# Replacing the full barrier between the layer-1 projection stage and the block-attention stage with finer semaphore waits, with a new scratch layout and a reordered last unit

A Trainium2 kernel in raw Bass, reviewed for correctness before it was run.

## The reference

~~~python
import numpy as np
import jax
import jax.numpy as jnp
def _softmax(x, axis=-1):
    return jax.nn.softmax(x, axis=axis)
def _gelu(x):
    return jax.nn.gelu(x, approximate=True)
def _silu(x):
    return jax.nn.silu(x)
def _sigmoid(x):
    return jax.nn.sigmoid(x)
def _layernorm(x, axis=-1, eps=1e-05):
    m = jnp.mean(x, axis=axis, keepdims=True)
    v = jnp.var(x, axis=axis, keepdims=True)
    return (x - m) / jnp.sqrt(v + eps)
def _scatter_add(tgt, idx, src, axis=0):
    return tgt.at[idx].add(src)
def _segment_sum(src, seg, n):
    return jax.ops.segment_sum(src, seg, n)
kernel_name = 'mk_prb_d2_jaxref_r4_605626'
def setup_inputs(seed: int=0):
    np.random.seed(seed)
    _w = jnp.asarray
    def _L0_attn_setup():
        import math
        import jax, jax.numpy as jnp
        import numpy as np
        N_HEAD = 16
        def _rope_cos_sin(l, head_dim):
            scale = jnp.arange(0, head_dim, 2, dtype=jnp.float32)[:head_dim // 2]
            freqs = 1.0 / 10000.0 ** scale
            angles = jnp.arange(l, dtype=jnp.float32)[:, None] * freqs[None, :]
            return (jnp.cos(angles), jnp.sin(angles))
        def _rope_apply(x, cos, sin):
            b, l, h, hd = x.shape
            xp = x.astype(jnp.float32).reshape(b, l, h, hd // 2, 2)
            xr, xi = (xp[..., 0], xp[..., 1])
            c = cos[None, :, None, :]
            s = sin[None, :, None, :]
            out_r = xr * c - xi * s
            out_i = xr * s + xi * c
            out = jnp.stack([out_r, out_i], axis=-1).reshape(b, l, h, hd)
            return out.astype(x.dtype)
        key = jax.random.key(seed)
        ks = jax.random.split(key, 9)
        b, l, d = (2, 512, 256)
        sc = 1.0 / math.sqrt(d)
        inp = {'x': jax.random.normal(ks[0], (b, l, d), dtype=jnp.float32), 'Wq': jax.random.normal(ks[1], (d, d), dtype=jnp.float32) * sc, 'bq': jnp.zeros((d,), dtype=jnp.float32), 'Wk': jax.random.normal(ks[2], (d, d), dtype=jnp.float32) * sc, 'bk': jnp.zeros((d,), dtype=jnp.float32), 'Wv': jax.random.normal(ks[3], (d, d), dtype=jnp.float32) * sc, 'bv': jnp.zeros((d,), dtype=jnp.float32), 'Wo': jax.random.normal(ks[4], (d, d), dtype=jnp.float32) * sc, 'bo': jnp.zeros((d,), dtype=jnp.float32)}
        return inp
    _L0_attn_in = _L0_attn_setup()
    def _L0_ffn_setup():
        import jax, jax.numpy as jnp
        import numpy as np
        B, T, D, E, H, K = (4, 512, 256, 8, 512, 2)
        key = jax.random.key(seed)
        k0, k1, k2, k3 = jax.random.split(key, 4)
        x = jax.random.normal(k0, (B, T, D), dtype=jnp.float32)
        router_w = jax.random.normal(k1, (E, D), dtype=jnp.float32) * D ** (-0.5)
        w1 = jax.random.normal(k2, (E, D, H), dtype=jnp.float32) * D ** (-0.5)
        w2 = jax.random.normal(k3, (E, H, D), dtype=jnp.float32) * H ** (-0.5)
        return {'x': x, 'router_w': router_w, 'w1': w1, 'w2': w2}
    _L0_ffn_in = _L0_ffn_setup()
    def _L1_attn_setup():
        import jax, jax.numpy as jnp
        import numpy as np
        HEAD = 8
        BLOCK = 64
        D_MODEL = 256
        key = jax.random.key(seed)
        ks = jax.random.split(key, 9)
        d = D_MODEL
        s = 0.02
        return {'src': jax.random.normal(ks[0], (4, 1024, d), dtype=jnp.float32), 'Wq': jax.random.normal(ks[1], (d, d), dtype=jnp.float32) * s, 'bq': jax.random.normal(ks[2], (d,), dtype=jnp.float32) * s, 'Wk': jax.random.normal(ks[3], (d, d), dtype=jnp.float32) * s, 'bk': jax.random.normal(ks[4], (d,), dtype=jnp.float32) * s, 'Wv': jax.random.normal(ks[5], (d, d), dtype=jnp.float32) * s, 'bv': jax.random.normal(ks[6], (d,), dtype=jnp.float32) * s, 'Wo': jax.random.normal(ks[7], (d, d), dtype=jnp.float32) * s, 'bo': jax.random.normal(ks[8], (d,), dtype=jnp.float32) * s}
    _L1_attn_in = _L1_attn_setup()
    def _L1_ffn_setup():
        import jax, jax.numpy as jnp
        import numpy as np
        B, T, C, H, E = (4, 512, 256, 512, 8)
        CAPACITY_FACTOR = 1.0
        key = jax.random.key(seed)
        ks = jax.random.split(key, 5)
        scale = 0.02
        return {'x': jax.random.normal(ks[0], (B, T, C), dtype=jnp.float32), 'Wg': jax.random.normal(ks[1], (E, C), dtype=jnp.float32) * scale, 'W1': jax.random.normal(ks[2], (E, H, C), dtype=jnp.float32) * scale, 'W2': jax.random.normal(ks[3], (E, C, H), dtype=jnp.float32) * scale, 'W3': jax.random.normal(ks[4], (E, H, C), dtype=jnp.float32) * scale}
    _L1_ffn_in = _L1_ffn_setup()
    _d = {'L0_attn_x': _L0_attn_in['x'], 'L0_attn_Wq': _L0_attn_in['Wq'], 'L0_attn_bq': _L0_attn_in['bq'], 'L0_attn_Wk': _L0_attn_in['Wk'], 'L0_attn_bk': _L0_attn_in['bk'], 'L0_attn_Wv': _L0_attn_in['Wv'], 'L0_attn_bv': _L0_attn_in['bv'], 'L0_attn_Wo': _L0_attn_in['Wo'], 'L0_attn_bo': _L0_attn_in['bo'], 'L0_ffn_router_w': _L0_ffn_in['router_w'], 'L0_ffn_w1': _L0_ffn_in['w1'], 'L0_ffn_w2': _L0_ffn_in['w2'], 'L1_attn_Wq': _L1_attn_in['Wq'], 'L1_attn_bq': _L1_attn_in['bq'], 'L1_attn_Wk': _L1_attn_in['Wk'], 'L1_attn_bk': _L1_attn_in['bk'], 'L1_attn_Wv': _L1_attn_in['Wv'], 'L1_attn_bv': _L1_attn_in['bv'], 'L1_attn_Wo': _L1_attn_in['Wo'], 'L1_attn_bo': _L1_attn_in['bo'], 'L1_ffn_Wg': _L1_ffn_in['Wg'], 'L1_ffn_W1': _L1_ffn_in['W1'], 'L1_ffn_W2': _L1_ffn_in['W2'], 'L1_ffn_W3': _L1_ffn_in['W3']}
    _x0 = _d['L0_attn_x']
    _d['L0_attn_x'] = jax.random.normal(jax.random.fold_in(jax.random.key(seed), 1), (2, 2048, 256), dtype=_x0.dtype)
    del _x0
    return _d
def reference(L0_attn_x, L0_attn_Wq, L0_attn_bq, L0_attn_Wk, L0_attn_bk, L0_attn_Wv, L0_attn_bv, L0_attn_Wo, L0_attn_bo, L0_ffn_router_w, L0_ffn_w1, L0_ffn_w2, L1_attn_Wq, L1_attn_bq, L1_attn_Wk, L1_attn_bk, L1_attn_Wv, L1_attn_bv, L1_attn_Wo, L1_attn_bo, L1_ffn_Wg, L1_ffn_W1, L1_ffn_W2, L1_ffn_W3):
    def _L0_attn_ref(x, Wq, bq, Wk, bk, Wv, bv, Wo, bo):
        import math
        import jax, jax.numpy as jnp
        import numpy as np
        N_HEAD = 16
        def _rope_cos_sin(l, head_dim):
            scale = jnp.arange(0, head_dim, 2, dtype=jnp.float32)[:head_dim // 2]
            freqs = 1.0 / 10000.0 ** scale
            angles = jnp.arange(l, dtype=jnp.float32)[:, None] * freqs[None, :]
            return (jnp.cos(angles), jnp.sin(angles))
        def _rope_apply(x, cos, sin):
            b, l, h, hd = x.shape
            xp = x.astype(jnp.float32).reshape(b, l, h, hd // 2, 2)
            xr, xi = (xp[..., 0], xp[..., 1])
            c = cos[None, :, None, :]
            s = sin[None, :, None, :]
            out_r = xr * c - xi * s
            out_i = xr * s + xi * c
            out = jnp.stack([out_r, out_i], axis=-1).reshape(b, l, h, hd)
            return out.astype(x.dtype)
        b, l, d = x.shape
        h = N_HEAD
        hd = d // h
        q = (x @ Wq + bq).reshape(b, l, h, hd)
        k = (x @ Wk + bk).reshape(b, l, h, hd)
        v = (x @ Wv + bv).reshape(b, l, h, hd)
        cos, sin = _rope_cos_sin(l, hd)
        q = _rope_apply(q, cos, sin)
        k = _rope_apply(k, cos, sin)
        score = jnp.einsum('blhd,bmhd->bhlm', q, k) / math.sqrt(hd)
        ctx = jnp.einsum('bhlm,bmhd->blhd', score, v).reshape(b, l, d)
        return ctx @ Wo + bo
    def _L0_ffn_ref(x, router_w, w1, w2):
        import jax, jax.numpy as jnp
        import numpy as np
        B, T, D, E, H, K = (4, 512, 256, 8, 512, 2)
        Bb, Tt, Dd = x.shape
        N = Bb * Tt
        logits = jnp.einsum('btd,ed->bte', x, router_w)
        top_vals, top_idx = jax.lax.top_k(logits, K)
        top_w = jax.nn.softmax(top_vals, axis=-1)
        xf = x.reshape(N, Dd)
        h = jnp.einsum('nd,edh->enh', xf, w1)
        h = jnp.square(jax.nn.relu(h))
        y = jnp.einsum('enh,ehd->end', h, w2)
        idx_f = top_idx.reshape(N, K)
        w_f = top_w.reshape(N, K)
        y_sel = y[idx_f, jnp.arange(N)[:, None]]
        out = jnp.einsum('nk,nkd->nd', w_f, y_sel)
        return out.reshape(Bb, Tt, Dd)
    def _L1_attn_ref(src, Wq, bq, Wk, bk, Wv, bv, Wo, bo):
        import jax, jax.numpy as jnp
        import numpy as np
        HEAD = 8
        BLOCK = 64
        D_MODEL = 256
        B, S, D = src.shape
        H, bs = (HEAD, BLOCK)
        dk = D // H
        nb = S // bs
        q = (src @ Wq + bq).reshape(B, nb, bs, H, dk)
        k = (src @ Wk + bk).reshape(B, nb, bs, H, dk)
        v = (src @ Wv + bv).reshape(B, nb, bs, H, dk)
        scores = jnp.einsum('bnqhd,bnkhd->bhnqk', q, k) * dk ** (-0.5)
        probs = jax.nn.softmax(scores, axis=-1)
        out = jnp.einsum('bhnqk,bnkhd->bnqhd', probs, v).reshape(B, S, D)
        return out @ Wo + bo
    def _L1_ffn_ref(x, Wg, W1, W2, W3):
        import jax, jax.numpy as jnp
        import numpy as np
        B, T, C, H, E = (4, 512, 256, 512, 8)
        CAPACITY_FACTOR = 1.0
        b, t, c = x.shape
        e = Wg.shape[0]
        n = b * t
        capacity = max(1, int(CAPACITY_FACTOR * n / e))
        x_flat = x.reshape(n, c)
        scores = (x_flat @ Wg.T).T
        top_vals, token_idx = jax.lax.top_k(scores, capacity)
        token_w = jax.nn.softmax(top_vals, axis=-1)
        xg = x_flat[token_idx]
        h = jax.nn.silu(jnp.einsum('eic,ehc->eih', xg, W1)) * jnp.einsum('eic,ehc->eih', xg, W3)
        y = jnp.einsum('eih,ech->eic', h, W2) * token_w[..., None]
        out = jnp.zeros_like(x_flat).at[token_idx.reshape(-1)].add(y.reshape(-1, c))
        return out.reshape(b, t, c)
    x = L0_attn_x
    xn = _layernorm(x, axis=-1)
    x = x + _L0_attn_ref(xn, L0_attn_Wq, L0_attn_bq, L0_attn_Wk, L0_attn_bk, L0_attn_Wv, L0_attn_bv, L0_attn_Wo, L0_attn_bo) + _L0_ffn_ref(xn, L0_ffn_router_w, L0_ffn_w1, L0_ffn_w2)
    xn = _layernorm(x, axis=-1)
    x = x + _L1_attn_ref(xn, L1_attn_Wq, L1_attn_bq, L1_attn_Wk, L1_attn_bk, L1_attn_Wv, L1_attn_bv, L1_attn_Wo, L1_attn_bo) + _L1_ffn_ref(xn, L1_ffn_Wg, L1_ffn_W1, L1_ffn_W2, L1_ffn_W3)
    return x
_drawn_inputs = setup_inputs
def setup_inputs(seed=0):
    import zlib
    import numpy as np
    out = dict(_drawn_inputs(seed))
    spreads = {'L0_attn_bq': (0.0, 0.406),
     'L0_attn_bk': (0.0, 0.1),
     'L0_attn_bv': (0.0, 0.1),
     'L0_attn_bo': (0.0, 2.0)}
    factors = {'L0_ffn_router_w': 8.0,
     'L0_ffn_w1': 8.0,
     'L0_ffn_w2': 8.0,
     'L1_attn_Wq': 52.629,
     'L1_attn_bq': 64.0,
     'L1_attn_Wk': 52.345,
     'L1_attn_bk': 64.0,
     'L1_attn_Wv': 50.97,
     'L1_attn_bv': 64.0,
     'L1_attn_Wo': 50.796,
     'L1_attn_bo': 64.0,
     'L1_ffn_Wg': 64.0,
     'L1_ffn_W1': 64.0,
     'L1_ffn_W2': 64.0,
     'L1_ffn_W3': 64.0}
    for name, (base, spread) in spreads.items():
        noise = np.random.default_rng([zlib.crc32(name.encode()), seed]).standard_normal(out[name].shape)
        drawn = base * np.exp(spread * noise) if base else spread * noise
        out[name] = jnp.asarray(drawn.astype(out[name].dtype))
    for name, factor in factors.items():
        out[name] = (out[name] * factor).astype(out[name].dtype)
    return out
~~~

## The kernel before

This version passed the check below.

Parts that the change does not touch are left out, as marked.

~~~python
import concourse.bass as bass
from concourse import mybir
from contextlib import ExitStack
F32 = mybir.dt.float32
BF16 = mybir.dt.bfloat16
F32R = mybir.dt.float32r
I32 = mybir.dt.int32
U32 = mybir.dt.uint32
ALU = mybir.AluOpType
ACT = mybir.ActivationFunctionType
AX = mybir.AxisListType.X
P = 128
N, D = 4096, 256
NB, L = 2, 2048
NT = N // P
BT = L // P
DC = D // P
E, H = 8, 512
HC = H // P
TOPK = 2
NH0, HD0 = 16, 16
JR = HD0 // 2
NH1, DK = 8, 32
BLK = 64
CAP = N // E
ST0 = TOPK * N // P + E - 1
NPR = NT // 2
GT = 2
NG = NT // GT
SPAN = 2 * NT
REG = E * SPAN + E - 1
KVR = 2 * D + E
ROW = D + E
BIG = 8192.0
EPS = 1e-5
ds = bass.ds
RMAX = bass.bass_isa.ReduceOp.max
# ... lines 38 to 41 left out
class Step:
# ... lines 43 to 47 left out
    def at_least(self, k):
        return not isinstance(self.half, int) or self.t >= k
def in_range(s, n):
    return not isinstance(s.half, int) or 0 <= s.t < n
def two_layers(nc, x, wqkv0, bq0, bkv0, wo0, bo0, rw0, w1_0, w2_0,
               wqkv1, bqk1, bv1, wo1, bo1, wg1, w13_1, w2_1, cos_q, sin_q, cos_k, sin_k, out):
    xs0_d = nc.dram_tensor("rows_by_expert", [REG * P, D + 1], F32).ap()
    y0_d = nc.dram_tensor("results_by_choice_and_token", [TOPK * N, D], F32).ap()
    xg1_d = nc.dram_tensor("rows_layer1", [N, ROW], F32).ap()
    x1_d = nc.dram_tensor("x_layer1", [N, D], F32).ap()
    xb1_d = nc.dram_tensor("x1_plus_bias", [N, D], F32).ap()
# ... lines 59 to 61 left out
    with ctx:
        def sb(name, shape, dt=F32):
            return ctx.enter_context(nc.sbuf_tensor(name, shape, dt))
        def sb_twice(name, shape):
            with nc.sbuf_tensor(name, shape, F32) as plain:
                pass
            return plain, sb(name + "_split", shape, F32R)
        def sem(name):
            return ctx.enter_context(nc.semaphore(name))
# ... lines 71 to 156 left out
        EM = NT // 2
        SC = E * NT
# ... lines 159 to 177 left out
        sc_all = tail[:, 0:2 * E * NT].bitcast(F32).rearrange("p (e t) -> p e t", e=E)
        sc_by_h = tail[:, 0:2 * E * NT].bitcast(F32).rearrange("p (q h) -> p h q", h=2)
        e_cmp = tail[:, 2 * E * NT:3 * E * NT]
        used = [0]
        def work(shape, reset=False, split=False):
            if reset:
                used[0] = 0
            n = 1
            for k in shape:
                n *= k
            v = (rws if split else rw)[:, used[0]:used[0] + n]
            used[0] += n
            assert used[0] <= 6912, used[0]
# ... lines 191 to 193 left out
                v = v.rearrange("p (a b c) -> p a b c", a=shape[0], b=shape[1])
            elif len(shape) == 4:
                v = v.rearrange("p (a b c d) -> p a b c d", a=shape[0], b=shape[1], c=shape[2])
            return v
        bank = [ctx.enter_context(nc.psum_tensor(f"bank{i}", [P, 512], F32)) for i in range(4)]
        banks47 = ctx.enter_context(nc.psum_tensor("banks47", [P, 4, 512], F32))
        bank += [banks47[:, i, :] for i in range(4)]
        consts, consts_q, consts_b = sem("consts_loaded"), sem("consts_of_q_loaded"), sem("late_consts_loaded")
        bias_in = sem("bias_loaded")
        made = sem("constants_made")
        w1_in, w2_in = sem("k_tables_and_w1_loaded"), sem("w2_of_experts_loaded")
        stage_end = sem("stage_ended")
        seq = sem("vector_chain")
        pseq = sem("pool_chain")
        def end_stage(eng, n):
            eng.drain().then_inc(stage_end, 1)
            eng.wait_ge(stage_end, 5 * (n - 2))
        block = ctx.enter_context(nc.Block())
        XP, NX = 4, 8
        a_xn = work([NX, 2, D + 1], reset=True)
        a_x = work([XP, 2, D])
        x_in = [sem(f"x_loaded_{i}") for i in range(XP)]
        mom_r, std_r, rs_r, nm_r, xn_r = (sem("moments"), sem("std"), sem("rstd"), sem("mean_rstd"), sem("xn_ready"))
        aT_ps, aT_sb, k_ps, v_ps, v_sb, lg_sb = (sem("xT_in_psum"), sem("xT_ready"), sem("k_in_psum"), sem("v_in_psum"),
                                                 sem("v_ready"), sem("logits_ready"))
        kprod, krot, st_ps = sem("k_products"), sem("k_rotated"), sem("ktv_in_psum")
        bias_r = sem("bias_parts_ready")
        top_m = sem("top_found")
        hotb_r, rank_ps, slot_r = sem("one_hots_ready"), sem("ranks_in_psum"), sem("slots_ready")
        before_r = sem("tokens_before_counted")
        sc0_out = [sem(f"rows_scattered_{i}") for i in range(4)]
        table_r = sem("tile_table_ready")
# ... lines 226 to 232 left out
        XB = 4
        c_xg = work([XB, D], reset=True)
        c_xT = work([2, DC, P])
        c_r = work([2, H])
        c_w1 = rt[:, 0:2 * DC * H].rearrange("p (b c n) -> p b c n", b=2, c=DC)
        c_sq = work([2, H])
        c_y = work([XB, D])
        o = 2 * DC * H
        c_hi = rts[:, o:o + XB * H].rearrange("p (b c n) -> p b c n", b=XB, c=HC)
# ... lines 242 to 246 left out
        NE = NT - 16
        TB = (3, 0)
        QT = 4
        NQ = NT // QT
        Q_BANKS = ((4, 5), (0, 7))
# ... lines 252 to 255 left out
        QE = 6
# ... lines 257 to 271 left out
        NU, DB = NT // 2, 4
        class Unit:
            def __init__(self, turn, k, width):
                self.turn, self.k, self.width = turn, k, width
                self.u, self.pair = width * turn + k, width // 2 * turn + k // 2
            def back(self, j):
                q = self.k - j
                return Unit(self.turn + q // self.width, q % self.width, self.width)
            def at_least(self, n):
                return not isinstance(self.turn, int) or self.u >= n
        d_x = work([DB, 2, D], reset=True)
        d_st, d_mv = work([2, 2, 6]), work([2, 2, 2])
        d_sd, d_rs, d_nm = work([2, 2]), work([2, 2]), work([2, 2])
        d_xb = work([2, 2, D])
        d_y = rt[:, 0:3 * L // 2].rearrange("p (b k i n) -> p b k i n", b=3, k=TOPK, i=2)
        d_xn = rt[:, 3 * L // 2:3 * L // 2 + 4 * D].rearrange("p (b i n) -> p b i n", b=2, i=2)
        d_hi, d_lo = (rts[:, o:o + 4 * D].rearrange("p (b c n) -> p b c n", b=2, c=DC)
                      for o in (3 * L // 2 + 4 * D, 3 * L // 2 + 8 * D))
        dy_in = [sem(f"expert_results_loaded_{i}") for i in range(3)]
        x1_r = sem("x1_complete")
        qk1_ps, qk1_sb, vs_ps, v1_sb = sem("qk1_in_psum"), sem("qk1_ready"), sem("values_scores_in_psum"), sem("v1_ready")
        xlo_d, sc_kept = sem("xT_low_ready"), sem("scores_kept")
        wq1_r, xb_r, bo1_ps = sem("wqkv1_split"), sem("bias_added_to_x1"), sem("bias_of_values_in_psum")
        NP = NH1 // 2
        e_y = work([4, D], reset=True)
        e_xb = work([2, D])
        e_o = work([2, D])
        e_oT = work([2, DC, P])
        e_mx = work([NH1])
        e_rc = work([2, NH1])
        VC = DK + 1
        e_p = work([2, NH1, BLK])
        e_pT = work([NP, P])
        e_v = work([2, 2, 2, 2 * NP * VC]).rearrange("p u b h (s g d) -> p u b h s g d", s=2, d=VC)
        e_av = work([2, NH1 * VC]).rearrange("p b (h d) -> p b h d", d=VC)
        bit_f = work([NT])
        e_part = sb("e_part", [P, 2], BF16)
        thr_r = sem("threshold_ready")
        thr = sb("thr", [P, 1], I32)
        missed = sb("missed", [P, 1], I32)
        scmax = sb("scmax", [P, E])
        nscmax = sb("nscmax", [P, E])
        pmax = sb("pmax", [P, E])
        vz = sem("v_spread_cleared")
        vl, xbl = sem2("v_tile_loaded"), sem2("xb1_tile_loaded")
        s_ps, mx_r, sub_r, p_r, rc_r = (sem("att_in_psum"), sem("row_max"), sem("shifted"), sem("exp_ready"),
                                        sem("row_rcp"))
        pT_ps, pT_sb, o_ps, o_sb, oT_ps, oT_sb = (sem("pT_in_psum"), sem("pT_ready"), sem("o_in_psum"), sem("o_ready"),
# ... lines 320 to 325 left out
        SR = NT // 2
        SH, HT = SR + 3, 4
        VS, VP = 3, SH + NT // HT
        av_sb = sem("values_product_ready")
        ones_r = sem("one_hots1_ready")
        pid_r, tile_f = sem("low_times_partition"), sem("low_times_tile")
        rank1 = sem("ranks1")
        slots1 = sem("slots1")
        f1 = r1[:, :, :].rearrange("p e n -> p (e n)")
        TE = CAP // P
# ... lines 336 to 363 left out
        def _(sp):
# ... lines 365 to 439 left out
            def store_x1(i):
                sp.wait_ge(ao_sb, i + 1)
                sp.dma_start(rows(x1_d, i).rearrange("p (c n) -> p c n", c=DC), x_tile(i))\
                  .then_inc(x1_out[i % 4] if i < NE else x1_late, 16)
            sp.wait_ge(xn_r, NT)
            for i in range(2):
# ... lines 446 to 475 left out
            def load_x1(u):
                if u >= DB:
                    sp.wait_ge(xn_r, NT + 2 * (u - DB + 1))
                    sp.wait_ge(xb_r, u - DB + 1)
                if 2 * u == NE:
                    sp.wait_ge(x1_late, 16 * (NT - NE))
# ... lines 482 to 509 left out
            def load_v(u):
                if u >= 2:
                    sp.wait_ge(o_ps, 2 * u - 2)
                for b in range(2):
                    for hp in range(2):
                        sp.dma_start(e_v[BLK * hp:BLK * hp + BLK, u % 2, b, hp, :, :, 0:DK],
                                     v_all[BLK * b:BLK * b + BLK, hp, 2 * u:2 * u + 2, :]
                                     .rearrange("p t (g d) -> p t g d", d=DK)).then_inc(vl[u % 2], 16)
            for u in range(NU):
                store_unit(u)
# ... lines 520 to 523 left out
                if u == NU - 2:
                    sp.wait_ge(v1_sb, 1)
                    sp.wait_ge(vz, 1)
                    load_v(0)
            for par in range(2):
                sp.wait_ge(xn1_out[par], 16 * (NU // 2))
                sp.wait_ge(xb1_out[par], 16 * (NU // 2))
            end_stage(sp, 3)
            def load_w13(s, parts=range(DC)):
# ... lines 533 to 538 left out
            def load_xb1(s):
                sp.dma_start(e_xb[:, s.par, :], rows(xb1_d, s.t)).then_inc(xbl[s.par], 16)
            def store_e(s, more=True):
                sp.wait_ge(fin_r, s.t + 1)
                sp.dma_start(rows(out, s.t), e_y[:, s.t % 4, :]).then_inc(fin_out[s.t % 4], 16)
# ... lines 544 to 576 left out
        def _(pe):
# ... lines 578 to 764 left out
                pe.wait_ge(wq1_r, 3)
                pe.wait_ge(y_sb, ST0)
                for c in range(DC):
                    last = pe.matmul(bank[7][:, 0:D], bv1_b[:, c, :], wo1_s[:, c, :], start=c == 0, stop=c == DC - 1)
                last.then_inc(bo1_ps, 1)
            def transpose_unit(v):
                pe.wait_ge(xn_r, NT + 2 * (v.u + 1))
                if v.at_least(2):
                    pe.wait_ge(xlo_d, v.u - 1)
                par = v.k % 2
                for c in range(DC):
                    for i in range(2):
                        last = pe.transpose(bank[par][:, (2 * c + i) * P:(2 * c + i + 1) * P],
                                            d_xn[:, par, i, c * P:(c + 1) * P], ident[:, :])
                last.then_inc(aT_ps, 1)
            def queries_keys(v):
                pe.wait_ge(xlo_d, v.u + 1)
                for b in range(2):
                    if v.at_least(1):
                        pe.wait_ge(qk1_sb, 4 * v.u + 2 * b - 2)
                    for j in (2 * b, 2 * b + 1):
                        k = 0
                        for c in range(DC):
                            for w, x in ((wq1_hi, d_hi), (wq1_hi, d_lo), (wq1_lo, d_hi)):
                                last = pe.matmul(bank[2 + b][:, j % 2 * D:(j % 2 + 1) * D], w[:, c, j * P:(j + 1) * P],
                                                 x[:, v.k % 2, c, :], start=k == 0, stop=k == 3 * DC - 1)
                                k += 1
                    last.then_inc(qk1_ps, 1)
            def values_scores(v):
                if v.at_least(1):
                    pe.wait_ge(bo1_ps, 2)
                else:
                    pe.wait_ge(ao_sb, NT)
                if v.at_least(2):
                    pe.wait_ge(sc_kept, v.u - 1)
                par = v.k % 2
                for i in range(2):
# ... lines 802 to 807 left out
                last.then_inc(vs_ps, 1)
            def project_before(v):
                queries_keys(v.back(1))
                values_scores(v.back(1))
            for i in range(NE, NT):
                attend(i)
                if i == NE:
                    bias_of_values()
            transpose_unit(Unit(0, 0, 2))
            for u in (1, 2, 3):
                transpose_unit(Unit(u // 2, u % 2, 2))
                project_before(Unit(u // 2, u % 2, 2))
            with pe.Fori(2, NU // 2) as m:
                for k in range(2):
                    transpose_unit(Unit(m, k, 2))
                    project_before(Unit(m, k, 2))
            project_before(Unit(NU // 2, 0, 2))
            end_stage(pe, 3)
            def count(s, r, bk):
                pe.wait_ge(part_r, 2 * s.t + r + 1)
                pe.matmul(bank[bk][:, D:D + 1], same_e[:, :], e_part[:, r:r + 1], start=True, stop=True).then_inc(cnt_ps, 1)
            def step_e(s, search=False, extra=None):
                if in_range(s, NT):
                    if s.at_least(1):
                        pe.wait_ge(sub_r, s.t)
                    for j in range(2):
                        for b in range(2):
                            q = s.t * P + BLK * b
                            for g in range(4):
                                last = pe.matmul(banks47[BLK * b:BLK * b + BLK, g, BLK * j:BLK * j + BLK],
                                                 qk_all[DK * g:DK * g + DK, j, q:q + BLK],
                                                 qk_all[DK * g:DK * g + DK, DC + j, q:q + BLK],
                                                 start=True, stop=True, tile_position=(DK * g, BLK * b))
                    last.then_inc(s_ps, 1)
                if s.at_least(1) and in_range(s.back(1), NT):
                    b = s.back(1)
                    pe.wait_ge(p_r, b.t + 1)
                    if b.at_least(1):
                        pe.wait_ge(pT_sb, b.t)
                    for g in range(NP):
                        last = pe.transpose(bank[0][:, g * P:(g + 1) * P],
                                            e_p[:, b.par, 2 * g:2 * g + 2, :], ident[:, :])
                    last.then_inc(pT_ps, 1)
                if search:
                    count(s, 0, 3)
                if s.at_least(3) and in_range(s.back(3), NT):
                    b = s.back(3)
                    pe.wait_ge(oT_sb, b.t + 1)
                    if b.at_least(1):
# ... lines 857 to 860 left out
                    last.then_inc(y1_ps, 1)
                if extra is not None:
                    extra()
                if s.at_least(1) and in_range(s.back(1), NT):
                    b = s.back(1)
                    pe.wait_ge(vl[b.half % 2], 64 * (b.half // 2 + 1))
                    pe.wait_ge(pT_sb, b.t + 1)
                    if b.at_least(1):
                        if VS < b.t <= VP:
                            pe.wait_ge(av_sb, b.t - VS)
                        else:
                            pe.wait_ge(o_sb, b.t)
                    for k in range(2):
# ... lines 874 to 880 left out
                if s.at_least(2) and in_range(s.back(2), NT):
# ... lines 882 to 886 left out
                    for c in range(DC):
                        last = pe.transpose(bank[2][:, c * P:(c + 1) * P], e_o[:, b.par, c * P:(c + 1) * P], ident[:, :])
                    last.then_inc(oT_ps, 1)
            def chosen_before():
                pe.wait_ge(rank1, 3)
                pe.matmul(bank[3][:, 0:2], earlier[:, :], s_tot, start=True, stop=True)
                pe.matmul(bank[3][:, 2:4], same_e[:, :], s_tot, start=True, stop=True).then_inc(rank1, 1)
            def ranks_T():
                pe.wait_ge(rank1, 6)
                for h in range(2):
                    last = pe.transpose(bank[3][:, D + h * P:D + (h + 1) * P], s_in[0][:, h * P:(h + 1) * P], ident[:, :])
                last.then_inc(rank1, 1)
            def sum_exp():
                pe.wait_ge(rank1, 9)
                pe.matmul(bank[3][:, 0:E], onesf, s_zp, start=True, stop=True).then_inc(rank1, 1)
            def add_slots(i):
                pe.wait_ge(wts_r, 1)
                pe.wait_ge(ones_r, 2 * i + 2)
                pe.wait_ge(pid_r, i + 1)
                pe.wait_ge(tile_f, i + 1)
                for c in range(HT * i, HT * i + HT):
                    for q in range(2):
                        last = pe.matmul(bank[3][:, D + q * P:D + (q + 1) * P], hot1_hi[:, c, q * P:(q + 1) * P],
                                         hot1_lo[:, c, :, q * 4:(q + 1) * 4, :],
                                         start=c == 0 and q == 0, stop=c == NT - 1 and q == 1)
                if i == NT // HT - 1:
                    last.then_inc(slots1, 1)
            for h in range(2):
                last = pe.transpose(bank[3][:, D + h * P:D + (h + 1) * P], sc_by_h[:, h, :], ident[:, :])
            last.then_inc(rank1, 1)
            for t in range(SR + 1):
                step_e(Step(t // 2, t % 2), search=t < SR)
            step_e(Step(SR // 2, 1), extra=chosen_before)
            step_e(Step(SR // 2 + 1, 0), extra=ranks_T)
            step_e(Step(SR // 2 + 1, 1), extra=sum_exp)
            step_e(Step(SR // 2 + 2, 0))
            for t in range(SH + 2, SH + 2 + NT // HT):
                step_e(Step(t // 2, t % 2), extra=lambda: add_slots(t - SH - 2))
            for t in range(SH + 2 + NT // HT, NT + 1):
                step_e(Step(t // 2, t % 2))
            def transpose_f(s):
                pe.wait_ge(fx_in[s.par], 16 * TE * (s.half + 1))
                if s.at_least(1):
                    pe.wait_ge(xlo_r, DC * s.t)
                for c in range(DC):
                    for i in range(TE):
                        last = pe.transpose(bank[4 + c][:, i * P:(i + 1) * P],
                                            f_xg[:, s.par, i, c * P:(c + 1) * P], ident[:, :])
                last.then_inc(fT_ps, 1)
            def hidden(s, first=False, last_expert=False):
# ... lines 937 to 968 left out
            def result(s, last_expert=False):
# ... lines 970 to 976 left out
                for i in range(TE):
# ... lines 978 to 982 left out
                    add_blocks(s, i, range(HC))
            def step_f(s, more=True, first=False):
                hidden(s, first, not more)
                if more and not first:
                    transpose_f(s.back(-1))
                if s.at_least(1) and more:
                    result(s.back(1))
            pe.wait_ge(sub_r, NT)
            transpose_f(Step(0, 0))
            step_e(Step(NT // 2, 1))
# ... lines 993 to 998 left out
        def _(act):
# ... lines 1000 to 1018 left out
            def copy_values(m):
                act.wait_ge(v_ps, m + 1)
                if m >= 2:
                    act.wait_ge(top_m, 2 * (m - 1))
                act.activation(a_lg[:, m % 2, :, :], banks47[:, 0:2, D:D + E], ACT.Copy).then_inc(lg_sb, 1)
                if m >= 3:
                    act.wait_ge(st_ps, m - 2)
# ... lines 1026 to 1121 left out
            def normal_unit(v):
# ... lines 1123 to 1126 left out
                for i in range(2):
                    act.activation(d_xn[:, v.k % 2, i, :], d_x[:, v.k, i, :], ACT.Identity,
                                   bias=d_nm[:, v.k % 2, i:i + 1], scale=d_rs[:, v.k % 2, i:i + 1]).then_inc(xn_r, 1)
            def keep_queries_keys(v):
                for j in range(2 * DC):
                    act.wait_ge(qk1_ps, 2 * v.u + j // 2 + 1)
                    act.activation(qk_all[:, j, ds(2 * P * v.u, 2 * P)], bank[2 + j // 2][:, j % 2 * D:(j % 2 + 1) * D],
                                   ACT.Identity, bias=bqk1_s[:, j:j + 1]).then_inc(qk1_sb, 1)
            def keep_values_scores(v):
                act.wait_ge(vs_ps, v.u + 1)
                both = banks47[:, v.k % 2 * 2:v.k % 2 * 2 + 2, :]
                act.activation(v_all[:, :, ds(2 * v.u, 2), :].rearrange("p h t n -> p t h n"),
                               both[:, :, 0:D].rearrange("p t (h n) -> p t h n", h=2), ACT.Copy).then_inc(v1_sb, 1)
                act.activation(sc_all[:, :, ds(2 * v.u, 2)].rearrange("p e t -> p t e"), both[:, :, D:D + E], ACT.Copy)\
                   .then_inc(sc_kept, 1)
            def step_d(v, more=True):
                if v.at_least(1) and more is not None:
                    high_xT(v.back(1))
                if more:
                    root_unit(v)
                    normal_unit(v)
                if v.at_least(2):
                    keep_queries_keys(v.back(2))
                    keep_values_scores(v.back(2))
            for k in range(DB):
                step_d(Unit(0, k, DB))
            with act.Fori(1, NU // DB) as m:
                for k in range(DB):
                    step_d(Unit(m, k, DB))
            step_d(Unit(NU // DB, 0, DB), more=False)
            step_d(Unit(NU // DB, 1, DB), more=None)
            end_stage(act, 3)
            def step_e(s):
                if s.at_least(1) and in_range(s.back(1), NT):
                    b = s.back(1)
                    act.wait_ge(pT_ps, b.t + 1)
                    if b.at_least(1):
                        act.wait_ge(o_ps, b.t)
                    act.activation(e_pT[:, :, :], bank[0][:, :], ACT.Copy).then_inc(pT_sb, 1)
                if s.at_least(3) and in_range(s.back(3), NT):
                    b = s.back(3)
                    act.wait_ge(y1_ps, b.t + 1)
                    if b.at_least(4):
                        act.wait_ge(fin_out[b.t % 4], 16 * (b.t // 4))
                    act.activation(e_y[:, b.t % 4, :], bank[2][:, D:2 * D], ACT.Copy).then_inc(y1_sb, 1)
                if in_range(s, NT):
                    act.wait_ge(sub_r, s.t + 1)
                    act.activation(e_p[:, s.par, :, :], e_p[:, s.par, :, :], ACT.Exp, scale=DK ** -0.5).then_inc(p_r, 1)
                if s.t >= SR:
                    copy_product(s.back(1))
                if s.at_least(2) and in_range(s.back(2), NT):
                    b = s.back(2)
                    act.wait_ge(oT_ps, b.t + 1)
# ... lines 1180 to 1222 left out
            def high_w2(s):
# ... lines 1224 to 1226 left out
                act.activation(f_whi[s.par][:, W13:W13 + W2], f_w[s.par][:, W13:W13 + W2], ACT.Copy)\
                   .then_inc(w2hi_r, 1)
            def step_f(s, e, more=True):
                for hb in range(HC):
                    act.wait_ge(h13_ps, HC * s.t + hb + 1)
# ... lines 1232 to 1252 left out
            act.wait_ge(slots1, 1)
            act.wait_ge(s_ps, NT)
            high_x(Step(0, 0))
            step_e(Step(NT // 2, 1))
# ... lines 1257 to 1261 left out
        def _(dve):
# ... lines 1263 to 1404 left out
            link(dve.tensor_tensor(base_f, base_f, iota_t[:, :], ALU.add))
            dve.tensor_scalar(tile_r[:, :], base_f, float(P), None, ALU.mult).then_inc(table_r, 1)
            link(dve.tensor_copy(base_i, base_f))
            link(dve.tensor_scalar(base_i, base_i, 6, None, ALU.logical_shift_right))
# ... lines 1409 to 1491 left out
            def low_xT(u):
# ... lines 1493 to 1495 left out
                dve.tensor_tensor(d_lo[:, u % 2, :, :], bank[u % 2][:, :].rearrange("p (c n) -> p c n", c=DC),
                                  d_hi[:, u % 2, :, :].bitcast(F32), ALU.subtract).then_inc(xlo_d, 1)
            for i in range(NE, NT):
                add_attention(i)
# ... lines 1500 to 1505 left out
                    moments_unit(0)
                elif i == NE + 11:
                    scale_unit(0)
            for u in range(NU + 1):
                if 1 <= u < NU:
                    combine(u, 0)
                    combine(u, 1)
                    moments_unit(u)
                    scale_unit(u)
                if u >= 1:
                    low_xT(u - 1)
            dve.tensor_copy(bit_f[:, 1:NT], bit_i[:, 1:NT])
            dve.memset(bit_f[:, 0:1], -1.0)
            link(dve.memset(thr[:, :], 0))
            dve.sem_inc(thr_r, 1)
            end_stage(dve, 3)
            def judge(r):
                dve.wait_ge(cnt_ps, r + 1)
                dve.tensor_scalar(missed[:, :], bank[3][:, D:D + 1], CAP - 0.5, bit_f[:, ds(r, 1)],
                                  ALU.is_lt, ALU.mult).then_inc(cnt_used, 1)
                dve.wait_ge(cnt_used, r + 1)
                dve.scalar_tensor_tensor(thr[:, :], thr[:, :], bit_i[:, ds(r + 1, 1)], missed[:, :],
                                         ALU.bitwise_xor, ALU.bitwise_xor).then_inc(thr_r, 1)
            def propose(r, half):
                dve.wait_ge(thr_r, r + 1)
                with nc.allow_low_precision(reason="counts up to 256 are exact in bfloat16"):
                    dve.tensor_scalar(e_cmp, s_T, thr[:, :].bitcast(F32), None, ALU.is_ge, ALU.add,
                                      accum_out=e_part[:, half:half + 1]).then_inc(part_r, 1)
            def step_e(s, search=False, last=False, between=None):
                if in_range(s, NT):
                    dve.wait_ge(s_ps, s.t + 1)
                    sv = banks47[:, :, 0:P].rearrange("p g (j k) -> p g j k", j=2)
                    dve.tensor_reduce(e_mx.rearrange("p (g j) -> p g j", g=4), sv, AX, ALU.max).then_inc(mx_r, 1)
                    if VS <= s.back(2).t < VP:
                        b = s.back(2)
                        dve.wait_ge(av_sb, b.t - VS + 1)
                        if b.at_least(2):
                            dve.wait_ge(o_sb, b.t - 1)
                        dve.reciprocal(e_rc[:, b.par, :].unsqueeze(2), e_av[:, b.par, :, DK:VC]).then_inc(rc_r, 1)
                    if search:
                        judge(2 * s.t)
# ... lines 1547 to 1550 left out
                    dve.tensor_tensor(e_p[:, s.par, :, :].rearrange("p (g j) k -> p g j k", g=4), sv,
                                      over_last(e_mx, BLK).rearrange("p (g j) k -> p g j k", g=4),
                                      ALU.subtract).then_inc(sub_r, 1)
                if between is not None:
                    between(s)
                if search:
                    judge(2 * s.t + 1)
                    if not last:
                        propose(2 * s.t + 2, 0)
                if 0 <= s.back(1).t < VS or VP <= s.back(1).t < NT:
                    b = s.back(1)
                    dve.wait_ge(o_ps, b.t + 1)
                    if b.t >= VP:
                        dve.wait_ge(o_sb, VP)
                    o_v = bank[1][:, 0:NH1 * VC].rearrange("p (h d) -> p h d", d=VC)
                    dve.reciprocal(e_rc[:, b.par, :].unsqueeze(2), o_v[:, :, DK:VC]).then_inc(rc_r, 1)
                    dve.wait_ge(rc_r, b.t + 1)
                    if b.at_least(2):
                        dve.wait_ge(oT_ps, b.t - 1)
                    dve.tensor_tensor(e_o[:, b.par, :].rearrange("p (h d) -> p h d", h=NH1),
                                      o_v[:, :, 0:DK],
                                      over_last(e_rc[:, b.par, :], DK), ALU.mult).then_inc(o_sb, 1)
            dve.wait_ge(rank1, 1)
            link(dve.tensor_copy(s_T, bank[3][:, D:2 * D]))
            dve.sem_inc(rank1, 1)
            propose(0, 0)
            step_e(Step(0, 0), search=True)
            dve.tensor_reduce(pmax[:, :], sc_all[:, :, :], AX, ALU.max).then_inc(gmax, 1)
            for t in range(1, SR):
                step_e(Step(t // 2, t % 2), search=True, last=t == SR - 1)
            tau = thr[:, :].bitcast(F32)
            def mark_selected(s):
                dve.wait_ge(thr_r, NT + 1)
                dve.memset(s_ex[0], 1.0)
                dve.tensor_scalar(s_both[:, 0, :], s_T, tau, None, ALU.is_gt)
                link(dve.tensor_scalar(s_both[:, 1, :], s_T, tau, None, ALU.is_equal))
                for k in range(2):
                    last = dve.tensor_tensor_scan(s_in[k], s_ex[0], s_both[:, k, :], 0.0, ALU.mult, ALU.add)
                link(last)
                with nc.allow_low_precision(reason="counts up to 256 are exact in bfloat16"):
                    for k in range(2):
                        last = dve.tensor_copy(s_tot[:, k:k + 1], s_in[k][:, SC - 1:SC])
                last.then_inc(rank1, 1)
            step_e(Step(SR // 2, 0), between=mark_selected)
            def rank_selected(s):
                dve.wait_ge(rank1, 4)
                dve.tensor_copy(s_off, bank[3][:, 0:2])
                link(dve.tensor_scalar(s_need, bank[3][:, 2:3], -1.0, float(CAP), ALU.mult, ALU.add))
                dve.sem_inc(rank1, 1)
                dve.scalar_tensor_tensor(s_in[0], s_in[0], s_off[:, 0:1], s_both[:, 0, :], ALU.add, ALU.subtract)
                link(dve.scalar_tensor_tensor(s_in[1], s_in[1], s_off[:, 1:2], s_both[:, 1, :], ALU.add, ALU.subtract))
                dve.scalar_tensor_tensor(s_ex[0], s_in[1], s_need, s_both[:, 1, :], ALU.is_lt, ALU.mult)
                link(dve.scalar_tensor_tensor(s_ex[1], s_in[1], s_need, s_in[0], ALU.min, ALU.add))
                link(dve.tensor_tensor(s_ex[0], s_ex[0], s_both[:, 0, :], ALU.add))
                dve.scalar_tensor_tensor(s_in[0], s_ex[1], -BIG, s_ex[0], ALU.add, ALU.mult).then_inc(rank1, 1)
            def split_rank(s):
                dve.wait_ge(rank1, 7)
                dve.wait_ge(ex_r, 1)
                pos = bank[3][:, D:2 * D]
# ... lines 1610 to 1613 left out
                dve.sem_inc(rank1, 1)
                dve.tensor_reduce(s_zp, s_exp, AX, ALU.add).then_inc(rank1, 1)
                link(dve.tensor_scalar(s_ri[1], s_ri[0], 4, None, ALU.logical_shift_right))
                link(dve.tensor_scalar(s_ri[0], s_ri[0], 15, None, ALU.bitwise_and))
# ... lines 1618 to 1623 left out
            def weights_of_tokens(s):
                dve.wait_ge(rank1, 10)
                link(dve.reciprocal(rz[:, :], bank[3][:, 0:E]))
                dve.tensor_tensor(s_wt.rearrange("p t e -> p e t"), s_exp, over_last(rz[:, :], NT), ALU.mult)\
# ... lines 1628 to 1693 left out
            def keep_weight(s, e):
# ... lines 1695 to 1697 left out
                dve.tensor_copy(f_wg[:, s.par, :].unsqueeze(2), f_xg[:, s.par, :, D + e:D + e + 1]).then_inc(fwg_r, 1)
            def step_f(s, e, more=True):
                for hb in range(HC):
                    dve.wait_ge(g_r, HC * s.t + hb + 1)
# ... lines 1702 to 1733 left out
        def _(pool):
# ... lines 1735 to 1838 left out
            for u in range(NU):
                pool.wait_ge(x1_r, 2 * (u + 1))
                if u >= 2:
                    pool.wait_ge(xb1_out[u % 2], 16 * (u // 2))
                pool.tensor_tensor(d_xb[:, u % 2, :, :], d_x[:, u % DB, :, :], over_mid(bo1_s[:, :], 2), ALU.add).then_inc(xb_r, 1)
                if u >= NU - 3 and u < NU - 1:
                    clear_v(u - NU + 3)
# ... lines 1846 to 1849 left out
            pool.wait_ge(gmax, 2)
            pool.tensor_scalar(nscmax[:, :], scmax[:, :], -1.0, None, ALU.mult).then_inc(gmax, 1)
            def add_x(s):
                pool.wait_ge(xbl[s.par], 16 * (s.half + 1))
# ... lines 1854 to 1869 left out
            def normalise_values(b):
# ... lines 1871 to 1876 left out
                pool.tensor_tensor(e_o[:, b.par, :].rearrange("p (h d) -> p h d", h=NH1), e_av[:, b.par, :, 0:DK],
                                   over_last(e_rc[:, b.par, :], DK), ALU.mult).then_inc(o_sb, 1)
            for t in range(2, NT + 3):
                if 0 <= t - SH - 1 < NT // HT:
# ... lines 1881 to 1883 left out
                if t == NT - 2:
                    pool.wait_ge(s_ps, 17)
                    pool.wait_ge(slots1, 3)
                    pool.wait_ge(wts_out, 16)
# ... lines 1888 to 1912 left out
def kernel(**inputs):
# ... lines 1914 to 1929 left out
    cos_q = np.tile(cos.T, (NH0, 1))
    sin_q = np.tile(signed.transpose(2, 1, 0), (NH0, 1, 1)).reshape(P, 2 * L)
# ... lines 1932 to 1949 left out
    args = [nc.dram_tensor("in_" + k, v.shape, mybir.dt.from_np(v.dtype), kind="ExternalInput").ap()
            for k, v in arrays.items()]
    args.append(nc.dram_tensor("out_x", (N, D), F32, kind="ExternalOutput").ap())
# ... lines 1953 to 1956 left out
~~~

## The change

The change lets TensorE, ScalarE and VectorE run from the layer-1 projections into block attention and the expert-threshold search without waiting for all five engines. Each of the three only reports its arrival, and the waits that remain are tied to the data needed. For the last unit, values and scores come before queries and keys, so that the transposed scores (now in bank 0) and the first attention scores can start early. The attention scratch is laid out again so that the buffers used first lie past the projection stage's buffers, and VectorE waits for the arrivals only before its first write of `e_o`.

~~~diff
--- before.py
+++ after.py
@@ -205,10 +205,12 @@
         stage_end = sem("stage_ended")
         seq = sem("vector_chain")
         pseq = sem("pool_chain")
         def end_stage(eng, n):
+            arrive(eng)
+            eng.wait_ge(stage_end, 5 * (n - 2))
+        def arrive(eng):
             eng.drain().then_inc(stage_end, 1)
-            eng.wait_ge(stage_end, 5 * (n - 2))
         block = ctx.enter_context(nc.Block())
         XP, NX = 4, 8
         a_xn = work([NX, 2, D + 1], reset=True)
         a_x = work([XP, 2, D])
@@ -296,13 +298,14 @@
         e_y = work([4, D], reset=True)
         e_xb = work([2, D])
         e_o = work([2, D])
         e_oT = work([2, DC, P])
+        e_pT = work([NP, P])
+        work([44])
         e_mx = work([NH1])
         e_rc = work([2, NH1])
         VC = DK + 1
         e_p = work([2, NH1, BLK])
-        e_pT = work([NP, P])
         e_v = work([2, 2, 2, 2 * NP * VC]).rearrange("p u b h (s g d) -> p u b h s g d", s=2, d=VC)
         e_av = work([2, NH1 * VC]).rearrange("p b (h d) -> p b h d", d=VC)
         bit_f = work([NT])
         e_part = sb("e_part", [P, 2], BF16)
@@ -776,11 +779,11 @@
                     for i in range(2):
                         last = pe.transpose(bank[par][:, (2 * c + i) * P:(2 * c + i + 1) * P],
                                             d_xn[:, par, i, c * P:(c + 1) * P], ident[:, :])
                 last.then_inc(aT_ps, 1)
-            def queries_keys(v):
+            def queries_keys(v, halves=range(2)):
                 pe.wait_ge(xlo_d, v.u + 1)
-                for b in range(2):
+                for b in halves:
                     if v.at_least(1):
                         pe.wait_ge(qk1_sb, 4 * v.u + 2 * b - 2)
                     for j in (2 * b, 2 * b + 1):
                         k = 0
@@ -820,26 +823,36 @@
             with pe.Fori(2, NU // 2) as m:
                 for k in range(2):
                     transpose_unit(Unit(m, k, 2))
                     project_before(Unit(m, k, 2))
-            project_before(Unit(NU // 2, 0, 2))
-            end_stage(pe, 3)
+            last_u = Unit(NU // 2 - 1, 1, 2)
+            pe.wait_ge(xlo_d, NU)
+            values_scores(last_u)
+            queries_keys(last_u, [0])
+            pe.wait_ge(sc_kept, NU)
+            for h in range(2):
+                last = pe.transpose(bank[0][:, h * P:(h + 1) * P], sc_by_h[:, h, :], ident[:, :])
+            last.then_inc(rank1, 1)
             def count(s, r, bk):
                 pe.wait_ge(part_r, 2 * s.t + r + 1)
                 pe.matmul(bank[bk][:, D:D + 1], same_e[:, :], e_part[:, r:r + 1], start=True, stop=True).then_inc(cnt_ps, 1)
+            def scores(s):
+                if s.at_least(1):
+                    pe.wait_ge(sub_r, s.t)
+                else:
+                    pe.wait_ge(v1_sb, NU)
+                for j in range(2):
+                    for b in range(2):
+                        q = s.t * P + BLK * b
+                        for g in range(4):
+                            last = pe.matmul(banks47[BLK * b:BLK * b + BLK, g, BLK * j:BLK * j + BLK],
+                                             qk_all[DK * g:DK * g + DK, j, q:q + BLK],
+                                             qk_all[DK * g:DK * g + DK, DC + j, q:q + BLK],
+                                             start=True, stop=True, tile_position=(DK * g, BLK * b))
+                last.then_inc(s_ps, 1)
             def step_e(s, search=False, extra=None):
-                if in_range(s, NT):
-                    if s.at_least(1):
-                        pe.wait_ge(sub_r, s.t)
-                    for j in range(2):
-                        for b in range(2):
-                            q = s.t * P + BLK * b
-                            for g in range(4):
-                                last = pe.matmul(banks47[BLK * b:BLK * b + BLK, g, BLK * j:BLK * j + BLK],
-                                                 qk_all[DK * g:DK * g + DK, j, q:q + BLK],
-                                                 qk_all[DK * g:DK * g + DK, DC + j, q:q + BLK],
-                                                 start=True, stop=True, tile_position=(DK * g, BLK * b))
-                    last.then_inc(s_ps, 1)
+                if s.at_least(1) and in_range(s, NT):
+                    scores(s)
                 if s.at_least(1) and in_range(s.back(1), NT):
                     b = s.back(1)
                     pe.wait_ge(p_r, b.t + 1)
                     if b.at_least(1):
@@ -910,11 +923,12 @@
                                          hot1_lo[:, c, :, q * 4:(q + 1) * 4, :],
                                          start=c == 0 and q == 0, stop=c == NT - 1 and q == 1)
                 if i == NT // HT - 1:
                     last.then_inc(slots1, 1)
-            for h in range(2):
-                last = pe.transpose(bank[3][:, D + h * P:D + (h + 1) * P], sc_by_h[:, h, :], ident[:, :])
-            last.then_inc(rank1, 1)
+            scores(Step(0, 0))
+            queries_keys(last_u, [1])
+            arrive(pe)
+            pe.wait_ge(qk1_sb, 4 * NU)
             for t in range(SR + 1):
                 step_e(Step(t // 2, t % 2), search=t < SR)
             step_e(Step(SR // 2, 1), extra=chosen_before)
             step_e(Step(SR // 2 + 1, 0), extra=ranks_T)
@@ -1153,10 +1167,12 @@
             with act.Fori(1, NU // DB) as m:
                 for k in range(DB):
                     step_d(Unit(m, k, DB))
             step_d(Unit(NU // DB, 0, DB), more=False)
-            step_d(Unit(NU // DB, 1, DB), more=None)
-            end_stage(act, 3)
+            last_u = Unit(NU // DB - 1, DB - 1, DB)
+            keep_values_scores(last_u)
+            keep_queries_keys(last_u)
+            arrive(act)
             def step_e(s):
                 if s.at_least(1) and in_range(s.back(1), NT):
                     b = s.back(1)
                     act.wait_ge(pT_ps, b.t + 1)
@@ -1517,9 +1533,9 @@
             dve.tensor_copy(bit_f[:, 1:NT], bit_i[:, 1:NT])
             dve.memset(bit_f[:, 0:1], -1.0)
             link(dve.memset(thr[:, :], 0))
             dve.sem_inc(thr_r, 1)
-            end_stage(dve, 3)
+            arrive(dve)
             def judge(r):
                 dve.wait_ge(cnt_ps, r + 1)
                 dve.tensor_scalar(missed[:, :], bank[3][:, D:D + 1], CAP - 0.5, bit_f[:, ds(r, 1)],
                                   ALU.is_lt, ALU.mult).then_inc(cnt_used, 1)
@@ -1564,15 +1580,17 @@
                         dve.wait_ge(o_sb, VP)
                     o_v = bank[1][:, 0:NH1 * VC].rearrange("p (h d) -> p h d", d=VC)
                     dve.reciprocal(e_rc[:, b.par, :].unsqueeze(2), o_v[:, :, DK:VC]).then_inc(rc_r, 1)
                     dve.wait_ge(rc_r, b.t + 1)
+                    if b.t == 0:
+                        dve.wait_ge(stage_end, 5)
                     if b.at_least(2):
                         dve.wait_ge(oT_ps, b.t - 1)
                     dve.tensor_tensor(e_o[:, b.par, :].rearrange("p (h d) -> p h d", h=NH1),
                                       o_v[:, :, 0:DK],
                                       over_last(e_rc[:, b.par, :], DK), ALU.mult).then_inc(o_sb, 1)
             dve.wait_ge(rank1, 1)
-            link(dve.tensor_copy(s_T, bank[3][:, D:2 * D]))
+            link(dve.tensor_copy(s_T, bank[0][:, 0:D]))
             dve.sem_inc(rank1, 1)
             propose(0, 0)
             step_e(Step(0, 0), search=True)
             dve.tensor_reduce(pmax[:, :], sc_all[:, :, :], AX, ALU.max).then_inc(gmax, 1)
~~~

## The check

The check is the build for the chip, then a run in the instruction-level simulator with its race detector on. The run must end, and the outputs must be finite and agree with the reference within bounds. The ways it can end:

A. it passes
B. a data race: two accesses to the same memory (SBUF, PSUM or DRAM) that nothing orders, a PSUM bank conflict among them
C. a semaphore race: a wait that different increments can meet, or an increment or clear that is not ordered with a wait and can change what the wait sees
D. deadlock or hang: instructions wait on each other for ever, whether the build finds the cycle, the simulator stops, or the run times out
E. NaN or inf turns up in an output or on the way
F. wrong values: finite, but they differ from the reference by more than the check allows
G. a read of memory that was never written or still holds another tile's data, or an access out of bounds
H. the build refuses the kernel: no space, an operand or instruction that the hardware rules do not allow, or a check of the builder such as low-precision accumulation
I. the chip stops the program with an error

## The review, before the run

**Semaphore counts at the seam.** The last unit has u = 15 in both numberings, `Unit(7, 1, 2)` and `Unit(3, 3, 4)`.
- PE runs `values_scores(15)` after `pe.wait_ge(xlo_d, NU)`, so d_hi and d_lo are complete.
- `queries_keys(last_u, [0])` waits for qk1_sb ≥ 58, and half 1 waits for 60. ACT reaches both in `keep_queries_keys` of unit 14.
- ACT then keeps values and scores 15 (v1_sb and sc_kept reach 16), then queries and keys 15. PE issues in a matching order, so there is no cycle.
- `pe.wait_ge(qk1_sb, 4 * NU)` is 64, which ACT reaches.
- stage_end still gets five arrivals. DVE's `wait_ge(stage_end, 5)` needs SP and Pool, and no visible line makes their arrivals depend on attention work.

**PSUM.**
- Bank 0: the score transposes follow xlo_d = 16, so ACT and DVE have finished with unit 14's transpose. DVE copies s_T before sub_r 1, and PE rewrites the bank only after p_r 1. Safe.
- Bank 1: its last projection-stage readers are covered by xlo_d 16. Safe.
- Banks 2 and 3: the wait for 64 precedes the counts and all later writes. Safe.
- Banks 4–7: `scores(0)` follows sc_kept 16 and v1_sb 16. Safe.
- Accumulation: each queries/keys group finishes before the next `start` in its bank. Safe.

**Search inputs.** sc_all is ordered from ACT through sc_kept, PE and rank1 to DVE. The rank1 sequence keeps its values. The address of s_T is not shown, so an alias with projection scratch cannot be excluded.

**Scratch reuse, with numbers (fp32 columns of `rw`).**
- Projection stage: d_x 0–2048, small statistics 2048–2092, d_xb 2092–3116. Slot 1 of d_xb is 2604–3116.
- Attention stage: e_y 0–1024, e_xb 1024–1536, e_o 1536–2048, e_oT 2048–2560, **e_pT 2560–3072**, pad to 3116, then e_mx, e_rc, e_p (3140–4164), e_v to 6276, e_av to 6804, bit_f to 6836. The visible total is within 6912.
- e_mx, e_rc and e_p lie past d_xb. Safe against it.
- e_xb is loaded after `end_stage(sp, 3)`. Safe.
- e_o has the new stage_end wait. e_oT and e_y follow from e_o. Safe.
- e_pT moved from 3608–4120 into d_xb's columns: 44 columns of slot 0 and 468 of slot 1.

**Least trusted: the first write of e_pT.** ACT writes it in step 1 with `act.activation(e_pT[:, :, :], bank[0][:, :], ACT.Copy)`. Its only wait for tile 0 is `act.wait_ge(pT_ps, b.t + 1)`.

Going backwards, pT_ps 1 comes from p_r 1, then sub_r 1, then s_ps 1, then v1_sb 16. None of these comes from Pool or SP.

DVE's stage_end wait does not help. It stands before e_o, and that step needs o_ps, which PE produces from e_pT. It is therefore later than the write.

On the other side, Pool writes d_xb for unit 15 after x1_r 32, and SP's DMA then stores it to xb1_d. The completions of units 14 and 15 are collected only by SP's `sp.wait_ge(xb1_out[par], 16 * (NU // 2))`, before SP arrives. ACT arrives and goes on without waiting for stage_end, and PE does the same.

Other links reach only older units. `load_x1` orders Pool's additions up to unit 11 through xb_r. Pool's wait on xb1_out covers the store two units back. PE's wait through vl on the load of e_v comes after its transposes have raised pT_ps, and the load does not wait for those stores.

So ACT's write of e_pT is unordered with Pool's last writes of d_xb and with the outgoing DMA reads. In practice the store probably lands first, so the numbers might even be right. A detector that follows semaphore order should still report it.

**Numerics.** Arithmetic is unchanged and only the order of work moves.

Chances: A 0.11, B 0.79, C 0.02, D 0.03, E 0.01, F 0.01, G 0.01, H 0.02, I 0.00.
Forecast: B.

## The result

The version failed with a data race.

~~~text
RaceCondition: Single-core race (core 0)
WRITE(rw) without proper synchronization with prior op READ(rw) that updates xb1_stored_even to 128, but this WRITE only waited on xb1_stored_even >= 112. The prior op is SDMA packets on HWDGE queue of SP (qSPDynamicHW) engines 0,1,2,3,4,5,6,7,8,9,10,11,12,13,14,15 (#402 on engine 0).
Prior Instruction I-2036 :  SP DMACopy wait:S[bias_added_to_x1]>=15 out=[dt.float32@x1_plus_bias_set+917504:[[256, 128], [32768, 2], [1, 256]]] in=[dt.float32@rw_set+2092:[[6912, 128], [256, 2], [1, 256]]] queue=qSPDynamicHW mode=Copy oob_is_err=True cce_op=AluOpType.bypass single_packet=False ant_dge_precooked=True  update:S[xb1_stored_even]+=16
Current Instruction I-13683 : ACT Activation wait:S[pT_in_psum]>=1 out=[dt.float32@rw_set+2560:[[6912, 128], [1, 512]]] in=[dt.float32@bank0_set:[[512, 128], [1, 512]], 0, 1, 0] func=ActivationFunctionType.Copy  update:S[pT_ready]++1
~~~

## The repair

A later version passed the same check. Against the failing version:

~~~diff
--- before.py
+++ after.py
@@ -1172,18 +1172,20 @@
             keep_values_scores(last_u)
             keep_queries_keys(last_u)
             arrive(act)
             def step_e(s):
                 if s.at_least(1) and in_range(s.back(1), NT):
                     b = s.back(1)
                     act.wait_ge(pT_ps, b.t + 1)
                     if b.at_least(1):
                         act.wait_ge(o_ps, b.t)
+                    else:
+                        act.wait_ge(stage_end, 5)
                     act.activation(e_pT[:, :, :], bank[0][:, :], ACT.Copy).then_inc(pT_sb, 1)
                 if s.at_least(3) and in_range(s.back(3), NT):
                     b = s.back(3)
                     act.wait_ge(y1_ps, b.t + 1)
                     if b.at_least(4):
                         act.wait_ge(fin_out[b.t % 4], 16 * (b.t // 4))
                     act.activation(e_y[:, b.t % 4, :], bank[2][:, D:2 * D], ACT.Copy).then_inc(y1_sb, 1)
                 if in_range(s, NT):
                     act.wait_ge(sub_r, s.t + 1)
~~~

## Why

**Fault.** The change re-lays the attention scratch so that `e_pT = work([NP, P])` comes right after `e_oT`. It also replaces ACT's `end_stage(act, 3)` with `arrive(act)`. The new place overlaps a buffer from the projection stage, and ACT no longer waits for that buffer to be drained.

**Addresses (fp32 columns of `rw`).** `d_x` takes 2048 columns and the five statistics buffers take 44. So `d_xb` is 2092–3116, with slot 0 at 2092–2604 and slot 1 at 2604–3116. In the attention layout `e_y`, `e_xb`, `e_o` and `e_oT` end at 2560, so `e_pT` is 2560–3072. It covers 44 columns of slot 0 and 468 of slot 1. The tool prints the same starts, `rw_set+2092` for the read and `rw_set+2560` for the write.

**Reading the message.** The prior read is the store to `xb1_d`. Its output offset 917504, divided by 65536 elements per unit (2 tiles × 128 rows × 256), is unit 14. That agrees with `wait:S[bias_added_to_x1]>=15`. It is the eighth even store and takes `xb1_stored_even` to 8 × 16 = 128. The current write waits for `pT_in_psum` ≥ 1, and `pT_ps, b.t + 1` makes that tile 0, in ACT's step 1. The checker could order this write only after a count of 112, which is seven even stores, through unit 12.

**Why nothing orders them.** Going back from `pT_ps` 1, the visible waits are `p_r`, `sub_r`, `s_ps` and `v1_sb`. None passes through the completion of unit 14's store. The count of 128 is collected by SP's `sp.wait_ge(xb1_out[par], 16 * (NU // 2))`, and SP arrives only after it. The one `stage_end` wait the change adds, `if b.t == 0:` on DVE, stands before `e_o`. That point follows `o_ps` 1, which needs `pT_sb` 1, which is the increment of the racing write itself.

In the old layout `e_pT` was at 3608–4120, and it was `e_mx`, `e_rc` and `e_p` (2560–3608), besides `e_oT`, that shared columns with `d_xb`. `end_stage(act, 3)` and the same call on the other engines covered that. The new order of `work()` calls clears `e_p`, `e_mx` and `e_rc` and puts `e_pT` in their place.

**Repair.** Two added lines do it, `else:` and `act.wait_ge(stage_end, 5)`. They run for tile 0, just before the first write of `e_pT`. The fifth arrival cannot come before SP's, and SP's comes after both parities reach 128. Unit 14's store in slot 0 and unit 15's in slot 1 are therefore finished, and so are Pool's additions before them, because each store waits on `xb_r`. Later tiles follow in ACT's program order. This is a real ordering and does not merely silence the check.

It closes no cycle: ACT, PE and DVE all place their own `arrive` before any wait for 5, and the later version passed. DVE's wait before `e_o` is now implied through `pT_sb` and `o_ps`. The repair leaves it in place, and it plays no part in the cure.

**Not settled.** The run reports only the slot 0 pair; the slot 1 overlap with unit 15 follows from the arithmetic and was not reported. Which chain gives ACT the count of 112 cannot be told from the printed lines. Pool's wait at unit 14 has that value, but no printed link leads from there to ACT before this write.

## On a chip

It could do harm: if ACT writes while the store is still reading, the last 44 features of unit 14's second tile in `xb1_d` could hold transposed exponentials of attention scores, not yet normalised, and these go on into the output. The Trainium skill's page "DMA: Bandwidth & Descriptors" makes the completion semaphore the ordering a kernel author has for a DMA, and no wait on that store reaches this write. Whether the timing on a chip ever opens the window is not shown.

## The review in hindsight

The review named the fault and chose the right letter. The deciding step was to lay both stages out in columns of `rw`. It found `e_pT` on "44 columns of slot 0 and 468 of slot 1", then walked back from `pT_ps` 1 and met no line of SP or Pool. It also saw that DVE's `stage_end` wait comes too late, because `o_ps` is produced from `e_pT`.

Two small flaws remain. Its list of links, with `load_x1` reaching "up to unit 11", does not account for the run: the checker credited an even-store count of 112, through unit 12. Some link was therefore not listed, though the conclusion that only older units are covered held. And "In practice the store probably lands first" rests on no printed timing.

## What to carry to other kernels

When a full barrier is split into an arrival and later waits, list every buffer of the new stage that shares addresses with the old one, and find for each first write a wait that covers the old stage's last reads and writes there, outgoing DMA stores included. Check that the wait stands ahead of that write on a chain that reaches it: a wait on a consumer further down the chain does not protect the producer before it. When a layout is reordered to clear some buffers of an overlap, compute which buffer moved into the vacated columns.
